# A change to a kernel

A Trainium2 kernel in Tile. Each change is traced through the code before it is run; then its result is given, and at the end why.

## The inputs

The reference program's inputs, by name, type and shape:

~~~text
x: float32 [16, 128, 32, 32]
L0_conv_w_qkv: float32 [1536, 128]
L0_conv_b_qkv: float32 [1536]
L0_conv_w_out: float32 [128, 512]
L0_conv_b_out: float32 [128]
L1_conv_w1: float32 [128, 128, 3, 3]
L1_conv_w2: float32 [128, 128, 3, 3]
L1_conv_gamma1: float32 [128]
L1_conv_beta1: float32 [128]
L1_conv_gamma2: float32 [128]
L1_conv_beta2: float32 [128]
~~~

## The kernel

This version passes the check below. Parts that the changes do not touch are left out, as marked.

~~~python
from contextlib import ExitStack, nullcontext
import concourse.bass as bass
import concourse.tile as tile
from concourse import bass_isa, mybir
from concourse.bass import ts
from concourse.masks import make_identity
from concourse._compat import with_exitstack
F32 = mybir.dt.float32
BF16 = mybir.dt.bfloat16
AF = mybir.ActivationFunctionType
ALU = mybir.AluOpType
AX = mybir.AxisListType
PSUM = bass.MemoryType.PSUM
NH = 4
A_LEVELS = 15.0
W_LEVELS = 7.0
LANED = ((0, 2, slice(0, 64)), (1, 4, slice(64, 96)), (3, 4, slice(96, 128)))
BN_EPS = 1e-5
ALPHA_EPS = 1e-12
MAGIC = 12582912.0
FACTOR = 24.0
SUM_LIMIT = 1e20
SUM_RATIO = 8.0
def general_attention(nc, tc, xt, wqkv_sb, bqkv_sb, bv_bc, wo_sb, bo_sb, ident):
    P = 128
    B = len(xt)
    C, N = xt[0].shape
    HALF = 512
    NHF = N // HALF
    NCH = N // P
    IPH = HALF // P
    qscale = float(C) ** -0.5
    with ExitStack() as ph:
        pool = lambda name, bufs, **kw: ph.enter_context(tc.tile_pool(name=name, bufs=bufs, **kw))
# ... lines 35 to 44 left out
        def project_qk(b, h, part):
            which, hf = divmod(part, NHF)
            if part == 0:
                qk[b, h] = [
                    qkp.tile([P, N], F32, tag=f"qk{w}", name=f"qk{w}_{b}_{h}") for w in range(2)
                ]
            ps = ps_m.tile([P, HALF], F32, tag="mm", name=f"psqk_{b}_{h}_{part}")
# ... lines 52 to 60 left out
        def project_v(b, j):
            if j == 0:
                vs[b] = vp.tile([P, NCH, NH * P], F32, tag="v", name=f"v_{b}")
            ps = ps_m.tile([P, NH * P], F32, tag="mm", name=f"psv_{b}_{j}")
            nc.tensor.matmul(
                ps,
                lhsT=xt[b][:, ts(j, P)],
                rhs=wqkv_sb[:, 2].rearrange("p h o -> p (h o)"),
                start=True,
                stop=True,
            )
            nc.vector.tensor_tensor(vs[b][:, j, :], ps, bv_bc, ALU.add)
        def softmax(b, h, c):
            q, k = qk[b, h]
            ps = ps_s.tile([P, N], F32, tag="s", name=f"pss_{b}_{h}_{c}")
            for m in range(NHF):
                nc.tensor.matmul(
                    ps[:, ts(m, HALF)],
                    lhsT=q[:, ts(c, P)],
                    rhs=k[:, ts(m, HALF)],
                    start=True,
                    stop=True,
                )
            nmax = smp.tile([P, 1], F32, tag="nmax", name=f"nmax_{b}_{h}_{c}")
            nc.vector.tensor_reduce(nmax, ps, AX.X, ALU.max, negate=True)
            e = ep.tile([P, N], F32, tag="e", name=f"e_{b}_{h}_{c}")
            rsum = smp.tile([P, 1], F32, tag="rsum", name=f"rsum_{b}_{h}_{c}")
            nc.scalar.activation(e, ps, AF.Exp, bias=nmax, accum_out=rsum)
            rinv = smp.tile([P, 1], F32, tag="rinv", name=f"rinv_{b}_{h}_{c}")
            nc.vector.reciprocal(rinv, rsum)
            nc.gpsimd.tensor_scalar(e, e, rinv, 1.0, ALU.mult, ALU.mult)
            return e
        def transpose(b, h, c, e):
            hf, i = divmod(c, IPH)
            if i == 0:
                pts[b, h, hf] = ptp.tile([P, NCH, HALF], F32, tag="pt", name=f"pt_{b}_{h}_{hf}")
            pt = pts[b, h, hf]
            for g in range(NCH // 4):
                ps = ps_t.tile([P, 4, P], F32, tag="t", name=f"pst_{b}_{h}_{c}_{g}")
                for r in range(4):
                    nc.tensor.transpose(ps[:, r, :], e[:, ts(4 * g + r, P)], ident)
                dst = pt[:, 4 * g : 4 * g + 4, ts(i, P)]
                if g % 2 == 0:
# ... lines 104 to 106 left out
        def attend(b, h, hf):
            if (h, hf) == (0, 0):
                ots[b] = otp.tile([P, NH, N], F32, tag="ot", name=f"ot_{b}")
            pt = pts.pop((b, h, hf))
            ps = ps_m.tile([P, HALF], F32, tag="mm", name=f"psa_{b}_{h}_{hf}")
            for j in range(NCH):
                nc.tensor.matmul(
                    ps,
                    lhsT=vs[b][:, j, ts(h, P)],
# ... lines 116 to 120 left out
        def project_out(b, hf):
            ps = ps_m.tile([P, HALF], F32, tag="mm", name=f"pso_{b}_{hf}")
            for h in range(NH):
                nc.tensor.matmul(
                    ps,
                    lhsT=wo_sb[:, h, :],
                    rhs=ots[b][:, h, ts(hf, HALF)],
                    start=(h == 0),
                    stop=(h == NH - 1),
                )
            dst = xt[b][:, ts(hf, HALF)]
            nc.vector.scalar_tensor_tensor(dst, ps, bo_sb, dst, ALU.add, ALU.add)
        later = {}
        def at(step, fn, *args):
            later.setdefault(step, []).append((fn, args))
        for part in range(2 * NHF):
            project_qk(0, 0, part)
        for j in range(NCH):
# ... lines 139 to 141 left out
        step = 0
        while step < n_steps or later:
            if step < n_steps:
# ... lines 145 to 150 left out
                if (h, c) == (NH - 1, NCH - 1):
                    for hf in range(NHF):
                        at(step + 4 + hf, project_out, b, hf)
                if hi + 1 < len(heads) and c % 2 == 0:
# ... lines 155 to 160 left out
def fast_path(
    nc, tc, x, xturned, wqk, wvo, bo, bnp, x1d, y1d, out, bo_sb, bnp_sb, quad, wq, sc, flag, conv_weights,
    constants,
):
    P = 128
    B, C, N = x.shape
    HALF = 512
    NHF = N // HALF
    NCH = N // P
    Q = 32
    W = 32
    H = N // W
    NTAP = 9
    RPH = HALF // W
    NPAD = 3
    qscale = float(C) ** -0.5
    outer = ExitStack()
    keep = outer.enter_context(tc.tile_pool(name="keep", bufs=1))
    padp = outer.enter_context(tc.tile_pool(name="pad", bufs=1))
    qtp = outer.enter_context(tc.tile_pool(name="qt", bufs=2))
    sums = keep.tile([P, B * NH, N // Q], F32, name="sums")
    ones = sums[:, 0 : 2 * P // (N // Q), :].rearrange("p g k -> p (g k)")
    nc.gpsimd.memset(ones, 1.0)
    STATS = nc.vector.BN_STATS_DIM
    early = [keep.tile([P, (B - 1) * NHF, STATS], F32, name="early")]
    late = [keep.tile([P, 3 + 3 * STATS], F32, name="late")]
    nc.gpsimd.memset(late[0][:, 0:1], float((B - 1) * N))
    gb2 = [keep.tile([P, 2], F32, name=f"gb2_{n}") for n in range(3)]
    counted = [0]
    AWAY = range(0, B - 1)
    ys = [None if b in AWAY else keep.tile([P, N], F32, name=f"y{b}") for b in range(B)]
    pads = []
    for i in range(NPAD):
        t = padp.tile([P, H + 2, W + 2], BF16, name=f"pad{i}")
        nc.gpsimd.memset(t, 0.0)
        pads.append(t)
    def quantize(b, src, scale, bias, r0=0, r1=H):
        cut = slice(r0 * W, r1 * W)
        t = qtp.tile([P, (r1 - r0) * W], F32, tag="qt", name="qt")
        if b == B - 1 and scale == A_LEVELS and r1 == H:
            nc.vector.tensor_scalar(t, src[:, cut], scale, 0.0, ALU.mult, ALU.max)
        else:
            nc.scalar.activation(t, src[:, cut], AF.Relu, bias=bias, scale=scale)
        nc.vector.tensor_scalar(t, t, A_LEVELS, MAGIC, ALU.min, ALU.add)
        into = pads[b % NPAD][:, r0 + 1 : r1 + 1, 1 : W + 1]
        t = t.rearrange("p (h w) -> p h w", w=W)
        if b == B - 1:
            return nc.vector.tensor_scalar(into, t, MAGIC, FACTOR, ALU.subtract, ALU.mult)
        return nc.vector.tensor_scalar(into, t, MAGIC, None, ALU.subtract)
    def place(n, b, i):
        if b < B - 1:
            return early[n][:, b * NHF + i, :]
        k = 3 + i * STATS
        return late[n][:, k : k + STATS]
    def gather(n):
        nc.vector.bn_aggr(late[n][:, 1:3], early[n].rearrange("p g s -> p (g s)"))
        nc.vector.tensor_scalar(
            late[n][:, 2:3], late[n][:, 2:3], float((B - 1) * N), None, ALU.mult
        )
    def conv(pool, tag, b, n, r, rows=RPH, group=None, after=None):
        ps = pool.tile([P, rows, W], F32, tag=tag, name=f"psc{n}_{b}_{r}")
        for tap in range(NTAP):
            dy, dx = divmod(tap, 3)
            last = nc.tensor.matmul(
                ps,
                lhsT=wq[n][:, tap, :],
# ... lines 227 to 230 left out
        ps = ps.rearrange("p h w -> p (h w)")
        if group is not None:
            with tc.issue_after(after) if after else nullcontext():
                nc.vector.bn_stats(place(n, b, group), ps)
        nc.scalar.copy(ys[b][:, r * W : (r + rows) * W], ps)
        return last
    def statistics(b, n):
        for hf in range(NHF):
            last = nc.vector.bn_stats(place(n, b, hf), ys[b][:, ts(hf, HALF)])
        return last
    gs = keep.tile([P, 2], F32, name="gs")
    be = keep.tile([P, 2], F32, name="be")
    eps = keep.tile([P, 1], F32, name="eps")
    STEP = 128.0
    cleared = nc.gpsimd.memset(eps, BN_EPS)
    down = keep.tile([P, 1], BF16, name="down")
    wsum = keep.tile([P, P], BF16, name="wsum")
    excess = keep.tile([P, 3], F32, name="excess")
    nc.gpsimd.memset(down, -STEP)
    own_lane = keep.tile([P, P // Q], F32, name="own_lane")
    nc.gpsimd.memset(own_lane, 0.0)
    for i in range(P // Q):
        nc.gpsimd.memset(own_lane[ts(i, Q), i : i + 1], 1.0)
    ss = keep.tile([P, 2], F32, name="ss")
    def bn_constants():
        for n, mult in enumerate((A_LEVELS, 1.0)):
            over = 1.0 / FACTOR if n == 0 else 1.0
            gamma, beta = bnp_sb[:, 2 * n : 2 * n + 1], bnp_sb[:, 2 * n + 1 : 2 * n + 2]
            nc.vector.tensor_scalar(gs[:, n : n + 1], gamma, sc[n], mult * over, ALU.mult, ALU.mult)
            shift = STEP if n == 0 else 0.0
            nc.vector.tensor_scalar(be[:, n : n + 1], beta, mult, shift, ALU.mult, ALU.add)
            nc.vector.tensor_scalar(ss[:, n : n + 1], sc[n], sc[n], over * over, ALU.mult, ALU.mult)
        for part in range(3):
            k = 4 + 2 * part
            nc.vector.tensor_scalar(gb2[part][:, 0:1], bnp_sb[:, k : k + 1], sc[1], None, ALU.mult)
            nc.vector.tensor_copy(gb2[part][:, 1:2], bnp_sb[:, k + 1 : k + 2])
    def bn_params(n, stats=None, gb=None):
        counted[0] += 1
        new = lambda what, k=1: keep.tile([P, k], F32, name=f"{what}{counted[0]}")
        mv = new("mv", 2)
        gamma, beta = (gs[:, n : n + 1], be[:, n : n + 1]) if gb is None else (gb[:, 0:1], gb[:, 1:2])
        nc.vector.bn_aggr(mv, late[n] if stats is None else stats)
        mean, var = mv[:, 0:1], mv[:, 1:2]
        rt = new("rt")
        nc.scalar.activation(rt, var, AF.Sqrt, bias=eps, scale=ss[:, n : n + 1])
        v = new("v")
        nc.vector.tensor_scalar(v, var, ss[:, n : n + 1], BN_EPS, ALU.mult, ALU.add)
        r = new("r")
        nc.vector.reciprocal(r, rt)
        t = new("t")
        nc.vector.tensor_scalar(t, r, r, v, ALU.mult, ALU.mult)
        nc.vector.tensor_scalar(t, t, -0.5, 1.5, ALU.mult, ALU.add)
        scale, bias = new("scale"), new("bias")
        nc.vector.tensor_scalar(scale, r, t, gamma, ALU.mult, ALU.mult)
        nc.vector.scalar_tensor_tensor(
            bias, mean, scale, beta, ALU.mult, ALU.subtract, reverse1=True
        )
        return scale, bias
    ext = keep.tile([P, 2, B], F32, name="ext")
    def sums_range(b):
        flat = sums[:, b * NH : (b + 1) * NH, :].rearrange("p g k -> p (g k)")
        nc.vector.tensor_reduce(ext[:, 0, b : b + 1], flat, AX.X, ALU.min)
        nc.vector.tensor_reduce(ext[:, 1, b : b + 1], flat, AX.X, ALU.max)
    def check_sums():
        sums_range(B - 1)
        bad = keep.tile([P, 1], F32, name="bad")
        even = keep.tile([P, B], F32, name="even")
# ... lines 298 to 304 left out
        worst = keep.tile([P, 1], F32, name="worst")
        nc.gpsimd.partition_all_reduce(worst, bad, P, bass_isa.ReduceOp.max)
        return worst
    with ExitStack() as ph:
        pool = lambda name, bufs, **kw: ph.enter_context(tc.tile_pool(name=name, bufs=bufs, **kw))
# ... lines 310 to 326 left out
        PH = P // 2
        TOP, BOTTOM = slice(0, PH), slice(PH, P)
        LANES = (TOP, BOTTOM)
        NK = NCH // 2
# ... lines 331 to 336 left out
        LAST = len(heads) - 1
        def product(out_, lhsT, rhs, start=True, stop=True):
            with tc.issue_after(pe[0]) if pe else nullcontext():
                done = nc.tensor.matmul(out_, lhsT=lhsT, rhs=rhs, start=start, stop=stop)
            pe[:] = [done.ins]
            return done
        lane = [0]
        def halves(out_, lhsT, rhs, start=True, stop=True):
            for t in (lane[0], 1 - lane[0]):
                done = product(out_[LANES[t]], lhsT(t), rhs, start, stop)
            return done
        def load(b, queue=nc.sync):
            xt[b] = xp.tile([P, N], F32, tag="x", name=f"x{b}")
            queue.dma_start(out=xt[b], in_=x[b])
        wqk_sb = once.tile([P, NH, 2 * P + 1], F32, tag="rows", name="wqk_sb")
        wvo_sb = once.tile([P, NH, 2 * P + 1], F32, tag="tiles", name="wvo_sb")
        xt[0] = xp.tile([P, N], F32, tag="x", name="x0")
        nc.sync.dma_start(out=wqk_sb[0 : P // 2, 0], in_=wqk[0 : P // 2, 0])
        nc.scalar.dma_start(out=wqk_sb[P // 2 :, 0], in_=wqk[P // 2 :, 0])
        for hf in range(NHF):
            for i, queue in enumerate((nc.sync, nc.scalar)):
                half = (ts(i, P // 2), ts(hf, HALF))
                queue.dma_start(out=xt[0][half], in_=x[0][half])
        def load_turned(b, j, queue=nc.sync):
            xts[b, j] = xtp.tile([P, 7, 2, PH], F32, tag="xt", name=f"xt_{b}_{j}")
            queue.dma_start(out=xts[b, j][:, 0:4], in_=xturned[b, j])
        def load_rest(behind):
            with tc.issue_after(behind):
                nc.scalar.dma_start(out=wqk_sb[:, 1:], in_=wqk[:, 1:])
                nc.scalar.dma_start(out=bo_sb, in_=bo)
                nc.scalar.dma_start(out=bnp_sb, in_=bnp)
                load_turned(0, 1)
                nc.sync.dma_start(out=wvo_sb, in_=wvo)
        def warm_up(n):
            for _ in range(n):
                product(unread, ones[:, 0:P], ones)
        at_sb = once.tile([P, NH, P], F32, name="at_sb")
        au_sb = once.tile([P, NH], F32, name="au_sb")
        bt_sb = once.tile([P, NH, P], F32, name="bt_sb")
        wb_sb = once.tile([P, 7, 2, PH], F32, name="wb_sb")
        bl_sb = once.tile([P, 2, P], F32, name="bl_sb")
        bo2_sb = once.tile([P, 1], F32, name="bo2_sb")
        def fold_a(h):
            wq_h, wk_h, bq_h = wqk_sb[:, h, 0:P], wqk_sb[:, h, P : 2 * P], wqk_sb[:, h, 2 * P :]
            if h == 0:
                ps = ps_m.tile([P, P], F32, tag="mm", name=f"ps_a_{h}")
                bias = ps_a.tile([P, 1], F32, tag="a1", name="ps_a_bias")
            else:
                ps = ps_s.tile([P, P + 1], F32, tag="s", name=f"ps_a_{h}")
                bias = ps[:, P:]
            product(ps[:, 0:P], wq_h, wk_h)
            product(bias, wk_h, bq_h)
            nc.vector.tensor_scalar(at_sb[:, h, :], ps[:, 0:P], qscale, None, ALU.mult)
            folded = nc.vector.tensor_scalar(au_sb[:, h : h + 1], bias, qscale, None, ALU.mult)
            if h == 0:
                with tc.issue_after(folded.ins):
                    load_turned(0, 0)
        def differences(v):
            nc.vector.tensor_tensor(v[:, S2], v[:, S3], v[:, A22], ALU.subtract)
            nc.vector.tensor_tensor(
                v[:, S1 : S4 + 1],
                v[:, A11 : A12 + 1],
                v[:, S2 : S2 + 1].to_broadcast([P, 2, *v.shape[2:]]),
                ALU.add,
            )
        def turned_differences(b, j):
            v = xts[b, j]
            nc.vector.tensor_tensor(v[:, S3], v[:, S3], v[:, A11], ALU.subtract)
            differences(v)
        def fold_b():
            ps = ps_m.tile([P, NH, P], F32, tag="mm", name="ps_b")
            for h in range(NH):
                product(ps[:, h, :], wvo_sb[:, h, 0:P], wvo_sb[:, h, P : 2 * P])
            nc.scalar.copy(bt_sb, ps)
        def place_b():
            for a in range(2):
                nc.scalar.copy(
                    wb_sb[:, 2 * a : 2 * a + 2],
                    bt_sb[:, :, LANES[a]].rearrange("p (q c) o -> p c q o", c=2),
                )
            nc.vector.tensor_tensor(wb_sb[:, S3], wb_sb[:, S3], wb_sb[:, A11], ALU.subtract)
            differences(wb_sb)
            nc.scalar.copy(bl_sb, bt_sb[:, 2:4])
            nc.vector.tensor_tensor(
                bl_sb[:, 0, BOTTOM], bt_sb[:, 2, BOTTOM], bt_sb[:, 2, TOP], ALU.subtract
            )
        def fold_bo():
            ps = ps_s.tile([P, 1], F32, tag="s", name="ps_bo")
            for h in range(NH):
                product(
                    ps,
                    wvo_sb[:, h, P : 2 * P],
                    wvo_sb[:, h, 2 * P :],
                    start=(h == 0),
                    stop=(h == NH - 1),
                )
            nc.vector.tensor_tensor(bo2_sb, ps, bo_sb, ALU.add)
        def project_u(g, hf, ps=None):
            b, h = heads[g]
            if hf == 0:
                us[g] = up.tile([P, N], F32, tag="u", name=f"u_{g}")
            if ps is None:
                ps = ps_m.tile([P, HALF], F32, tag="mm", name=f"psu_{g}_{hf}")
# ... lines 440 to 450 left out
        def project_v(k, pool_, tag):
            b = B - 1
            ps = pool_.tile([P, 2, 2 * P], F32, tag=tag, name=f"psv_{k}")
# ... lines 454 to 456 left out
            if k == 0:
                vlast.append(zp.tile([P, NK, 7, 2, PH], F32, tag="z", name="vlast"))
# ... lines 459 to 464 left out
        def keys_of(b, h, k):
            if b == B - 1 and h >= 2:
                return vlast[0][:, k, :, h - 2]
            return xts[b, k // 2][:, :, k % 2]
        def score(ps, b, g, j, queries, cut=slice(0, HALF)):
            halves(ps[:, cut], lambda t: xt[b][:, ts(2 * j + t, PH)], us[g][:, queries])
        def mix(e):
            nc.vector.tensor_tensor(e[:, T3], e[:, B12], e[:, B22], ALU.add)
            nc.vector.tensor_tensor(
                e[:, T1 : T2 + 1 : T2 - T1], e[:, B12 : B11 + 1], e[:, B11 : T3 + 1 : T3 - B11], ALU.subtract
            )
            return nc.vector.tensor_tensor(e[:, T4], e[:, T2], e[:, B21], ALU.add)
        def scores(g, k):
            b, h = heads[g]
            e = es[g, k] = ep.tile([P, 7, HALF], F32, tag="e", name=f"e_{g}_{k}")
            tiles = ((0, 1), (1, 1), (0, 0), (1, 0))
            for i, (c, m) in enumerate(tiles[2:] + tiles[:2] if (g, k) == (0, 0) else tiles):
                ps = ps_s.tile([P, HALF], F32, tag="s", name=f"pss_{g}_{k}_{i}")
# ... lines 483 to 489 left out
            if k == 0:
                sides[g] = esp.tile([P, NHF, HALF], F32, tag="es", name=f"es_{g}")
# ... lines 492 to 494 left out
        def attend(g, k):
            b, h = heads[g]
            e, v = es.pop((g, k)), keys_of(b, h, k)
            if k == 0:
                psa[g] = [
                    ps_a.tile([P, HALF], F32, tag=f"a{i}", name=f"psa_{g}_{i}") for i in range(4)
# ... lines 501 to 516 left out
        def evacuate(g):
            evs[g] = [evp.tile([P, HALF], F32, tag=f"s{i}", name=f"ev_{g}_{i}") for i in range(4)]
            for i in (1, 3, 2):
                nc.scalar.copy(evs[g][i], psa[g][i])
        def evacuate_rest(g):
            with tc.issue_after(stepped[0]):
                nc.scalar.copy(evs[g][0], psa.pop(g)[0])
        def combine(g, part):
            sa, sb, s3, sd = evs[g]
            if part == 0:
                y = avs[g, "y"] = evp.tile([P, HALF], F32, tag="y", name=f"y_{g}")
# ... lines 528 to 537 left out
            elif part == 2:
                with tc.issue_after(stepped[3]):
                    nc.scalar.copy(sa[BOTTOM], y[BOTTOM])
                avs[g] = avp.tile([P, N], F32, tag="av", name=f"av_{g}")
# ... lines 542 to 544 left out
        def quadrant_sums(total):
            n = total.shape[1] // Q
            part = smp.tile([P, n], F32, tag=f"part{n}", name="part")
            nc.vector.tensor_reduce(
                part,
                total.rearrange("p (k c) -> p k c", c=Q),
                AX.X,
                ALU.add,
                apply_transpose=True,
            )
            return part
        def sum_up(g):
            with tc.issue_after(combined[g + 1, 0]) if g + 1 < LAST else nullcontext():
                sides[g] = quadrant_sums(sides[g].rearrange("p a n -> p (a n)"))
        def inverse_sums(g, part, cut):
            n = (cut.stop - cut.start) // Q
            rinv = sums[:, g, cut.start // Q : cut.stop // Q]
            if g == LAST:
                ps = ps_m.tile([P, n], F32, tag="mm", name=f"psr_{g}_{cut.start}")
# ... lines 564 to 567 left out
            else:
                side = smp.tile([Q, P // Q, n], F32, tag="side", name=f"side_{g}")
                for a in range(P // Q):
                    nc.vector.tensor_copy(side[:, a, :], part[ts(a, Q), :])
                total = smp.tile([Q, n], F32, tag="total", name=f"total_{g}")
# ... lines 573 to 578 left out
            rb = rbp.tile([P, N], F32, tag="rb", name=f"rb_{g}")[:, cut]
            nc.vector.transpose(rb, rinv.unsqueeze(2).to_broadcast([P, n, Q]))
            return rb
        def normalise(g):
# ... lines 583 to 593 left out
            if h % 2 == 0:
                zs[b, h // 2] = zp.tile([P, 7, HALF], F32, tag="z", name=f"z_{b}_{h}")
# ... lines 596 to 604 left out
        def project_plain(g, m):
# ... lines 606 to 608 left out
            ps = pool_.tile([P, HALF], F32, tag=tag, name=f"pso_{g}_{m}")
            halves(ps, lambda t: bt_sb[:, h, LANES[t]], av[:, ts(m, HALF)])
            if h == 0:
                if m == 0:
                    avs["first"] = stp.tile([P, N], F32, tag="y", name=f"first_{b}")
                nc.scalar.copy(avs["first"][:, ts(m, HALF)], ps)
            else:
                if m == 0:
                    accs[b] = accp.tile([P, N], F32, tag="acc", name=f"acc_{b}")
                own = pjp.tile([P, HALF], F32, tag=("sa", "sb")[m], name=f"own_{m}")
# ... lines 619 to 622 left out
        def project_out(b, bank):
# ... lines 624 to 629 left out
            ps = ps_m.tile([P, HALF], F32, tag="mm", name=f"pso_{b}_{bank}")
# ... lines 631 to 642 left out
            if b not in pjs:
                names = ("sa", "sb", "s3", "sd", "y", "s2")
                pjs[b] = [pjp.tile([P, HALF], F32, tag=n, name=f"{n}_{b}") for n in names]
# ... lines 646 to 658 left out
        def gather_out(b, part):
# ... lines 660 to 668 left out
            else:
                pjs.pop(b)
                acc = accs[b] = accp.tile([P, N], F32, tag="acc", name=f"acc_{b}")
# ... lines 672 to 675 left out
        GROUPS = [(0, HALF), (HALF, 3 * N // 4), (3 * N // 4, N)]
        FIRST_UNIT = [0, NCH, NCH + NCH // 2, 2 * NCH]
        units, totals = {}, {}
        def group_unit(u):
            i = max(k for k in range(len(GROUPS)) if FIRST_UNIT[k] <= u)
            wide = HALF // (GROUPS[i][1] - GROUPS[i][0])
            return i, [wide * (u - FIRST_UNIT[i]) + m for m in range(wide)]
        def score_unit(u):
            b, h = heads[LAST]
            if u % 4 == 0:
                units[u // 4] = ep.tile([P, 7, HALF], F32, tag="e", name=f"e_{LAST}_{u}")
            e = units[u // 4][:, u % 4]
            i, keys = group_unit(u)
            ps = ps_s.tile([P, HALF], F32, tag="s", name=f"pss_{LAST}_{u}")
            n = HALF // len(keys)
            for m, key in enumerate(keys):
                score(ps, b, LAST, key, slice(*GROUPS[i]), slice(m * n, (m + 1) * n))
            exps[:] = [nc.scalar.activation(e, ps, AF.Exp).ins]
        def attend_unit(u):
# ... lines 695 to 700 left out
            if u == FIRST_UNIT[i]:
                psa[LAST, i] = ps_a.tile([P, HALF], F32, tag=f"a{i}", name=f"psa_{LAST}_{i}")[:, 0:n]
            elif u == FIRST_UNIT[i] + 1:
                if i == 0:
                    sides[LAST] = esp.tile([P, NHF, HALF], F32, tag="es", name=f"es_{LAST}")
                elif i == 2:
                    avs[LAST] = avp.tile([P, N], F32, tag="av", name=f"av_{LAST}")
# ... lines 708 to 726 left out
            elif u + 1 == FIRST_UNIT[i + 1]:
                if i == 0:
                    avs["last"] = stp.tile([P, N], F32, tag="y", name=f"y_{LAST}")
# ... lines 730 to 732 left out
        def normalise_group(i):
            b, h = heads[LAST]
            x1 = accs[b]
            cut = slice(*GROUPS[i])
            rb = inverse_sums(LAST, sides.pop((LAST, i)), cut)
            nc.vector.tensor_tensor(rb, avs.pop((LAST, i)), rb, ALU.mult)
            nc.vector.tensor_tensor(x1[:, cut], x1[:, cut], rb, ALU.add)
            done = quantize(b, x1, A_LEVELS, 0.0, cut.start // W, cut.stop // W)
            quantized[:] = [done.ins]
            if i == len(GROUPS) - 1:
                nc.sync.dma_start(out=x1d[b], in_=x1)
        filters = once.tile([P, 6, 3, P], BF16, name="filters")
        taps1 = wq[0].rearrange("p (y x) o -> p y x o", x=3)
        D = H // 4
        PAIRS = ((1, 2), (3, 4), (0, 5))
        works, ms = {}, {}
        def transform_weights():
            g0, g1, g2 = (taps1[:, y] for y in range(3))
            scaled = lambda to, tap, by: nc.vector.tensor_scalar(to, tap, by, None, ALU.mult)
            fused = lambda to, tap, by, other: nc.vector.scalar_tensor_tensor(
                to, tap, by, other, ALU.mult, ALU.add
            )
            with tc.issue_after(sums_added[0]):
# ... lines 756 to 764 left out
        def transform_rows(b):
            pad = pads[b % NPAD]
            works[b] = once.tile([P, 6, D, W + 2], BF16, tag="rows", name=f"rows_{b}")
# ... lines 768 to 771 left out
            t = once.tile([P, H + H // 2, row], BF16, tag="tiles", name=f"parts_{b}")
# ... lines 773 to 776 left out
            twos = parts.rearrange("p (i r) w -> p i (r w)", r=2)
            fused = lambda to, x_, by, y_: nc.vector.scalar_tensor_tensor(
                to, x_, by, y_, ALU.mult, ALU.add
            )
            nc.vector.tensor_tensor(steps2, pad[:, 2 : H + 2], pad[:, 0:H], ALU.subtract)
            fused(twos, fours(pad[:, 0:H], 1), -4.0, fours(pad[:, 2 : H + 2], 1))
            odd, even = twos[:, :, 0:row], twos[:, :, row : 2 * row]
            nc.vector.tensor_tensor(works[b][:, 2], even, odd, ALU.add)
            nc.vector.tensor_tensor(works[b][:, 3], even, odd, ALU.subtract)
            inner = fours(steps2, 1)
            fused(works[b][:, 4], inner[:, :, 0:row], 2.0, inner[:, :, row:])
            fused(works[b][:, 5], inner[:, :, 0:row], -2.0, inner[:, :, row:])
            fused(ends, fours(steps2, 0), -4.0, fours(steps2, 2))
        def rows_of(b, k):
            if k in (0, 5):
                ends = works[b][:, 0:2].rearrange("p k i w -> p (k i w)")
                return ends.rearrange("p (i r w) -> p i r w", r=2, w=W + 2)[:, :, k // 5]
            return works[b][:, k + 1]
        def rows_product(b, pair):
            ps = ps_m.tile([P, 2, D, W], F32, tag="mm", name=f"psw_{b}_{pair}")
            for i, k in enumerate(PAIRS[pair]):
                for dx in range(3):
                    halves(
# ... lines 800 to 805 left out
            if pair != 1:
                ms[b, pair] = qtp.tile([P, 2, 2, D * W], F32, tag="qt", name=f"m_{b}_{pair}")
# ... lines 808 to 810 left out
        def rows_output(b):
            inner, outer_ = ms.pop((b, 0)), ms.pop((b, 2))[:, 0]
            if b in AWAY:
                ys[b] = stp.tile([P, N], F32, tag="y", name=f"y_{b}")
            both = once.tile([P, 2, 2, D * W], F32, tag="tiles", name=f"both_{b}")
            nc.vector.tensor_tensor(both[:, 0], inner[:, :, 0], inner[:, :, 1], ALU.add)
            nc.vector.tensor_tensor(both[:, 1], inner[:, :, 0], inner[:, :, 1], ALU.subtract)
            y = ys[b].rearrange("p (i r w) -> p r i w", r=4, w=W)
            flat = lambda t: t.rearrange("p (i w) -> p i w", w=W)
            first, second = (lambda d: flat(both[:, d, 0])), (lambda d: flat(both[:, d, 1]))
            ends = inner[:, 0]
            fused = lambda to, d, by: nc.vector.scalar_tensor_tensor(
                to, second(d), by, first(d), ALU.mult, ALU.add
            )
            fused(y[:, 1], 1, 2.0)
# ... lines 826 to 836 left out
        def first_statistics(b):
            statistics(b, 0)
            if b in AWAY:
                nc.sync.dma_start(out=y1d[b - AWAY.start], in_=ys[b])
        def first_conv(r, rows, group):
            with tc.issue_after(attended[0]):
                attended[:] = [conv(ps_s, "s", B - 1, 0, r, rows, group, quantized[0]).ins]
        def keep_clock():
            ps = ps_a.tile([P, HALF], F32, tag="a1", name="unread")
            flat = wq[0].rearrange("p t o -> p (t o)")
            with tc.issue_after(attended[0]):
                for _ in range(16):
                    nc.tensor.matmul(
                        ps, lhsT=wq[1][:, 0, :], rhs=flat[:, 0:HALF], start=True, stop=True
                    )
        def weigh():
            ps = ps_a.tile([P, 3], F32, tag="a3", name="excess_ps")
            for n, (_, step, cols) in enumerate(LANED):
                for i in range(step):
                    with tc.issue_after(attended[0]):
                        attended[:] = [
                            nc.tensor.matmul(
                                ps[i * P // step : (i + 1) * P // step, n : n + 1],
                                lhsT=wsum[:, cols], rhs=down, start=True, stop=True,
                            ).ins
                        ]
            nc.scalar.copy(excess, ps)
        def preload(table):
            last = units[2 * NCH // 4 - 1]
            nc.scalar.activation(keep.tile([P, 1], F32, name="unused"), last[:, 3, HALF - 1 :], table)
        def load_second():
            with tc.issue_after(exps[0]):
                load(1, nc.scalar)
        def late_bn_constants():
            with tc.issue_after(sums_added[0]):
                bn_constants()
                with nc.allow_low_precision(reason="sums of nine integers up to seven are exact"):
                    nc.vector.tensor_reduce(wsum, wq[1].rearrange("p t o -> p o t"), AX.X, ALU.add)
        later = {}
        def at(step, half, fn, *args):
            later.setdefault(2 * step + half, []).append((fn, args))
        def run(step, half):
            for fn, args in later.pop(2 * step + half, ()):
                fn(*args)
        unread = ps_a.tile([P, 2 * P], F32, tag="a0", name="unread")
        warm_up(3)
        fold_a(0)
        for hf in range(NHF):
            warm_up(1)
            ps = ps_a.tile([P, HALF], F32, tag=f"a{2 + hf}", name=f"psu_0_{hf}")
# ... lines 887 to 901 left out
        for g in range(LAST):
# ... lines 903 to 924 left out
            elif b == B - 1 and h < 2:
                for m, (step, half) in enumerate((((4, 1), (5, 1)), ((4, 1), (5, 0)))[h]):
                    at(end + step, half, project_plain, g, m)
            if h == NH - 1:
# ... lines 929 to 937 left out
            if h == 2 and b + 1 < B:
# ... lines 939 to 941 left out
                at(end + 6, 1, turned_differences, b + 1, 1)
        for k, (step, half) in enumerate(((8, 0), (8, 1), (9, 1), (10, 1))):
            at(n_steps - 12 + step, half, project_v, k, *((ps_m, "mm") if k in (0, 3) else (ps_s, "s")))
        at(n_steps + 2, 1, gather, 0)
        for step in range(n_steps):
# ... lines 947 to 981 left out
    with ExitStack() as ph:
        pool = lambda name, bufs, **kw: ph.enter_context(tc.tile_pool(name=name, bufs=bufs, **kw))
# ... lines 984 to 986 left out
        statp = pool("stat", 1)
        ps_c = pool("ps_c", 8, space=PSUM)
        STEPS = [step for _, step, _ in LANED]
        TILES = [B // step for step in STEPS]
        lanes = lambda step: [slice(i * P // step, (i + 1) * P // step) for i in range(step)]
        OWN = 3 + 3 * STATS
        early2, late2 = [], []
        for n, (_, step, _) in enumerate(LANED):
            early2.append(statp.tile([P, (B // step - 1) * NHF, STATS], F32, name=f"early2_{n}"))
            late2.append(statp.tile([P, OWN * step], F32, name=f"late2_{n}"))
            nc.gpsimd.memset(late2[n][:, 0:1], float((B // step - 1) * N))
        scale1, bias1 = bn_params(0)
        for lo, hi in ((0, 2), (2, 4), (4, 6), (6, 8), (8, 11), (11, len(AWAY))):
            back = resp.tile([P, hi - lo, N], F32, name=f"back{lo}")
# ... lines 1001 to 1004 left out
        for b in range(NPAD, B):
            pads2.append(padf.tile([P, H + 2, W + 2], BF16, name=f"padf{b}"))
# ... lines 1007 to 1010 left out
        for part in range(3):
            for p in range(TILES[part]):
                results[part, p] = ys[2 * p if not part else 2 * p + (1, 9)[part - 1]]
                t = x1[part, p] = resp.tile([P, N], F32, name=f"res_{part}_{p}")
                nc.sync.dma_start(out=t, in_=x1h[part][ts(p, P)])
        newest = {}
        PLAIN = range(B - 4, B)
        def following(engine):
            return tc.issue_after(newest[engine]) if engine in newest else nullcontext()
        def clear(b):
            flat = pads2[b].rearrange("p h w -> p (h w)")
            row, end = W + 3, (H + 2) * (W + 2)
            sides = flat[:, 2 * W + 3 : 2 * W + 3 + (H - 1) * (W + 2)]
            with following("DVE") if b >= NPAD else nullcontext():
                engine, level = (nc.gpsimd if b < NPAD else nc.vector), (0.0 if b in PLAIN else STEP)
                engine.memset(flat[:, 0:row], level)
                engine.memset(flat[:, end - row : end], level)
                engine.memset(sides.rearrange("p (h w) -> p h w", w=W + 2)[:, :, 0:2], level)
        def quantize2(b, r0=0, r1=H):
            if b >= NPAD:
                clear(b)
            t = steps.tile([P, (r1 - r0) * W], BF16, tag="steps", name="steps")
# ... lines 1033 to 1036 left out
            else:
                with following("ACT"):
                    done = nc.scalar.activation(t, y, AF.Identity, bias=bias1, scale=scale1)
                newest["ACT"] = done.ins
            into = pads2[b][:, r0 + 1 : r1 + 1, 1 : W + 1]
            if b in PLAIN:
                nc.vector.tensor_scalar(t, t, STEP, STEP + A_LEVELS, ALU.max, ALU.min)
                t = t.rearrange("p (h w) -> p h w", w=W)
                done = nc.vector.tensor_scalar(into, t, STEP, None, ALU.subtract)
            else:
                t = t.rearrange("p (h w) -> p h w", w=W)
                done = nc.vector.tensor_scalar(into, t, STEP, STEP + A_LEVELS, ALU.max, ALU.min)
            newest["DVE"] = done.ins
        def place2(part, p, i):
            if p < TILES[part] - 1:
                return early2[part][:, p * NHF + i, :]
            k = 3 + i * STATS
            return late2[part][:, k : k + STATS]
        def spread(part, lo, n):
            t, step = late2[part], 2
            while step <= STEPS[part]:
                place = lanes(step)
                for i in range(step):
                    x = t[place[i ^ 1], lo : lo + n]
                    nc.vector.tensor_tensor(t[place[i], lo + n : lo + 2 * n], x, x, ALU.max)
                step, n = 2 * step, 2 * n
        def gather2(part):
            t = late2[part]
            nc.vector.bn_aggr(t[:, 1:3], early2[part].rearrange("p g s -> p (g s)"))
            count = float((TILES[part] - 1) * N)
            nc.vector.tensor_scalar(t[:, 2:3], t[:, 2:3], count, None, ALU.mult)
        def pair_conv(part, p, r0, n_rows, group=None):
            ps = ps_c.tile([P, n_rows, W], F32, tag="c", name=f"psd{part}_{p}_{r0}")
            for tap in range(NTAP):
                dy, dx = divmod(tap, 3)
                for i, lane in enumerate(lanes(STEPS[part])):
                    nc.tensor.matmul(
                        ps[lane],
                        lhsT=wq[1][:, tap, LANED[part][2]],
                        rhs=pads2[STEPS[part] * p + i][:, r0 + dy : r0 + dy + n_rows, dx : dx + W],
                        start=(tap == 0),
                        stop=(tap == NTAP - 1),
                    )
            ps = ps.rearrange("p h w -> p (h w)")
            if group is not None:
                nc.vector.bn_stats(place2(part, p, group), ps)
            with nullcontext() if part else following("ACT"):
                to = results[part, p][:, r0 * W : (r0 + n_rows) * W]
                if STEPS[part] * p in PLAIN:
                    done = nc.scalar.copy(to, ps)
                else:
                    shift = excess[:, part : part + 1]
                    done = nc.scalar.activation(to, ps, AF.Identity, bias=shift)
            newest["ACT"] = done.ins
        def convolve(part, p):
            last = p == TILES[part] - 1
            ends = (0, RPH, H - 8, H) if last else (0, 8, RPH, H) if not part and p == 0 else (0, RPH, H)
            for i, (r0, r1) in enumerate(zip(ends, ends[1:])):
                pair_conv(part, p, r0, r1 - r0, i if last else None)
            if not last:
                for hf in range(NHF):
                    with nullcontext() if part else following("DVE"):
                        nc.vector.bn_stats(place2(part, p, hf), results[part, p][:, ts(hf, HALF)])
            if p == TILES[part] - 2:
                gather2(part)
        BY_DMA = [(0, p) for p in (1, 3, 5, 7)]
        waiting, added = [], []
        def finish(part, p, scale, bias, ends=(0, N)):
            y = results[part, p]
            for lo, hi in zip(ends, ends[1:]):
                some = y[:, lo:hi]
                if part == 2 and p == 0 and hi <= N // 2:
                    nc.vector.tensor_scalar(some, some, scale, bias, ALU.mult, ALU.add)
                elif len(ends) > 2 and p == 0:
                    nc.scalar.activation(some, some, AF.Identity, bias=bias, scale=scale)
                elif lo == 0:
                    nc.scalar.activation(y, y, AF.Identity, bias=bias, scale=scale)
                to = outh[part][ts(p, P), lo:hi]
                if (part, p) in BY_DMA:
                    nc.gpsimd.dma_start(out=x1[part, p], in_=y, accum_op=ALU.add)
                    waiting.append((to, x1[part, p]))
                    continue
                added[:] = [nc.vector.tensor_tensor(some, some, x1[part, p][:, lo:hi], ALU.add)]
                sends = [(to, some)]
                sends = waiting + sends if part else sends + waiting
                waiting.clear()
                for to, what in sends:
                    nc.sync.dma_start(out=to, in_=what)
        def parameters(part):
            if part < 2:
                spread(part, 0, OWN)
                return bn_params(1, late2[part], gb2[part])
            apart = statp.tile([P, STEPS[part], OWN], F32, name="apart")
            nc.vector.tensor_tensor(
                apart,
                late2[part][:, 0:OWN].unsqueeze(1).to_broadcast([P, STEPS[part], OWN]),
                own_lane.unsqueeze(2).to_broadcast([P, STEPS[part], OWN]),
                ALU.mult,
            )
            together = ps_c.tile([P, STEPS[part] * OWN], F32, tag="c", name="together")
            nc.tensor.matmul(
                together, lhsT=quad, rhs=apart.rearrange("p s k -> p (s k)"), start=True, stop=True
            )
            return bn_params(1, together, gb2[part])
        for b in range(NPAD):
            clear(b)
        for r0, r1 in ((0, 10), (10, RPH + 2), (RPH + 2, H)):
            for b in range(2):
                quantize2(b, r0, r1)
        AHEAD = 7
# ... lines 1147 to 1172 left out
def quantized_convs(nc, tc, xt, wq, sc, bnp_sb, out):
    P = 128
    B = len(xt)
    C, N = xt[0].shape
    HALF = 512
    NHF = N // HALF
    W = 32
    H = N // W
    NTAP = 9
    RPH = HALF // W
    with ExitStack() as ctx:
        const = ctx.enter_context(tc.tile_pool(name="bn", bufs=1))
        padp = ctx.enter_context(tc.tile_pool(name="pad", bufs=1))
        yp = ctx.enter_context(tc.tile_pool(name="y", bufs=1))
        tp = ctx.enter_context(tc.tile_pool(name="tmp", bufs=3))
        ps_c = ctx.enter_context(tc.tile_pool(name="ps_c", bufs=6, space=PSUM))
        pads = []
        for b in range(B):
            t = padp.tile([P, H + 2, W + 2], BF16, tag=f"pad{b}", name=f"pad{b}")
            nc.gpsimd.memset(t, 0.0)
            pads.append(t)
        def quantize(b, src, scale, bias):
            t = tp.tile([P, N], F32, tag="qt", name="qt")
            nc.scalar.activation(t, src, AF.Relu, bias=bias, scale=scale)
            nc.vector.tensor_scalar(t, t, A_LEVELS, MAGIC, ALU.min, ALU.add)
            nc.gpsimd.tensor_scalar(
                pads[b][:, 1 : H + 1, 1 : W + 1],
                t.rearrange("p (h w) -> p h w", w=W),
                MAGIC,
                1.0,
                ALU.subtract,
                ALU.mult,
            )
        def conv(b, n, stats):
            y = yp.tile([P, N], F32, tag=f"y{b}", name=f"y{n}_{b}")
            for hf in range(NHF):
                ps = ps_c.tile([P, RPH, W], F32, tag="c", name=f"psc{n}_{b}_{hf}")
                for tap in range(NTAP):
                    dy, dx = divmod(tap, 3)
                    r0 = hf * RPH + dy
                    nc.tensor.matmul(
                        ps,
                        lhsT=wq[n][:, tap, :],
# ... lines 1216 to 1220 left out
                nc.scalar.copy(y[:, ts(hf, HALF)], flat)
                nc.vector.bn_stats(stats[:, b * NHF + hf, :], flat)
            return y
        def bn_params(n, stats, mult):
            new = lambda what: const.tile([P, 1], F32, name=f"{what}{n}")
            mv = const.tile([P, 2], F32, name=f"mv{n}")
            nc.vector.bn_aggr(mv, stats.rearrange("p g s -> p (g s)"))
            mean, var = mv[:, 0:1], mv[:, 1:2]
            v = new("v")
            nc.vector.tensor_scalar(v, var, sc[n], sc[n], ALU.mult, ALU.mult)
            nc.vector.tensor_scalar(v, v, BN_EPS, None, ALU.add)
            rt = new("rt")
            nc.scalar.activation(rt, v, AF.Sqrt)
            r = new("r")
            nc.vector.reciprocal(r, rt)
            t = new("t")
            nc.vector.tensor_scalar(t, r, r, v, ALU.mult, ALU.mult)
            nc.vector.tensor_scalar(t, t, -0.5, 1.5, ALU.mult, ALU.add)
            nc.vector.tensor_tensor(r, r, t, ALU.mult)
            scale, bias = new("scale"), new("bias")
            nc.vector.tensor_scalar(scale, r, sc[n], bnp_sb[:, 2 * n : 2 * n + 1], ALU.mult, ALU.mult)
            nc.vector.tensor_scalar(t, mean, scale, None, ALU.mult)
            nc.vector.tensor_tensor(bias, bnp_sb[:, 2 * n + 1 : 2 * n + 2], t, ALU.subtract)
            if mult != 1.0:
                nc.vector.tensor_scalar(scale, scale, mult, None, ALU.mult)
                nc.vector.tensor_scalar(bias, bias, mult, None, ALU.mult)
            return scale, bias
        stats = [
            const.tile([P, B * NHF, nc.vector.BN_STATS_DIM], F32, name=f"stats{n}") for n in range(2)
        ]
        ys = []
        for b in range(B):
            quantize(b, xt[b], A_LEVELS, 0.0)
            ys.append(conv(b, 0, stats[0]))
        scale1, bias1 = bn_params(0, stats[0], A_LEVELS)
        y2 = []
# ... lines 1257 to 1260 left out
        for b in range(B):
            t = tp.tile([P, N], F32, tag="ot", name="ot")
# ... lines 1263 to 1283 left out
):
    nc = tc.nc
    B, C, N = x.shape
    P = 128
    assert C == P
    NTAP = 9
    Q = 32
    NCH = N // P
    const = ctx.enter_context(tc.tile_pool(name="const", bufs=1))
    bo_sb = const.tile([P, 1], F32, name="bo_sb")
    bnp_sb = const.tile([P, 10], F32, name="bnp_sb")
    ident = const.tile([P, P], F32, name="ident")
    quad = const.tile([P, P], F32, name="quad")
    qrow = const.tile([P, Q], F32, name="qrow")
    def constants(after_pool, after_vector):
        with tc.issue_after(after_pool):
            make_identity(nc, ident)
        with tc.issue_after(after_vector):
            nc.vector.tensor_tensor(qrow, ident[:, 0:Q], ident[:, Q : 2 * Q], ALU.add)
            nc.vector.tensor_tensor(qrow, qrow, ident[:, 2 * Q : 3 * Q], ALU.add)
            nc.vector.tensor_tensor(qrow, qrow, ident[:, 3 * Q : 4 * Q], ALU.add)
            for a in range(P // Q):
                nc.vector.tensor_copy(quad[:, ts(a, Q)], qrow)
    wq, sc = [], []
    for n in range(2):
        wq.append(const.tile([P, NTAP, P], BF16, name=f"wq{n}"))
        sc.append(const.tile([P, 1], F32, name=f"s{n}"))
    def conv_weights(n, wp, behind):
        cw = (cw1, cw2)[n]
        raw = wp.tile([P, NTAP * P], F32, tag="raw", name=f"raw{n}")
        with tc.issue_after(behind):
            nc.scalar.dma_start(out=raw, in_=cw.rearrange("i t o -> i (t o)"))
        pmax = wp.tile([P, 1], F32, name=f"pmax{n}")
        nc.vector.tensor_reduce(pmax, raw, AX.X, ALU.max, apply_absolute_value=True)
        alpha = wp.tile([P, 1], F32, name=f"alpha{n}")
        nc.gpsimd.partition_all_reduce(alpha, pmax, P, bass_isa.ReduceOp.max)
        nc.vector.tensor_scalar(alpha, alpha, ALPHA_EPS, None, ALU.add)
        ralpha = wp.tile([P, 1], F32, name=f"ralpha{n}")
# ... lines 1322 to 1329 left out
    flag = const.tile([1, 1], mybir.dt.int32, name="flag")
# ... lines 1331 to 1335 left out
    with tc.If(rerun > 0):
        with tc.tile_pool(name="xres", bufs=1) as xres:
            xt = []
            for b in range(B):
                t = xres.tile([P, N], F32, tag=f"x{b}", name=f"xg{b}")
                nc.scalar.dma_start(out=t, in_=x[b])
                xt.append(t)
            with tc.tile_pool(name="gen", bufs=1) as gen:
                wqkv_sb = gen.tile([P, 3, NH, P], F32, name="wqkv_sb")
                nc.scalar.dma_start(out=wqkv_sb, in_=wqkvT)
                wo_sb = gen.tile([P, NH, P], F32, name="wo_sb")
                nc.scalar.dma_start(out=wo_sb, in_=wvo[:, :, P : 2 * P])
                bqkv_sb = gen.tile([P, 3, NH], F32, name="bqkv_sb")
                nc.scalar.dma_start(out=bqkv_sb, in_=bqkv)
                bv_bc = gen.tile([P, NH * P], F32, name="bv_bc")
                nc.scalar.dma_start(out=bv_bc, in_=bv.broadcast_to([P, NH * P]))
                general_attention(nc, tc, xt, wqkv_sb, bqkv_sb, bv_bc, wo_sb, bo_sb, ident)
            natural = xres.tile([P, NTAP, P], BF16, name="natural")
# ... lines 1354 to 1368 left out
):
# ... lines 1370 to 1379 left out
    lanes = ((0, 2), (1, 4), (3, 4))
    order = np.concatenate([np.arange(lo, c, step) for lo, step in lanes])
    laid = {
# ... lines 1383 to 1399 left out
        "bnp": np.stack(
            [np.asarray(v) for v in bn]
            + [np.tile(np.asarray(v)[lo::step], step) for lo, step in lanes for v in bn[2:]],
# ... lines 1403 to 1407 left out
    for name, a in laid.items():
        a = np.ascontiguousarray(a)
        arrays[f"in_{name}_dram"] = a
        args.append(
            nc.dram_tensor(
# ... lines 1413 to 1415 left out
    args.append(nc.dram_tensor("x1_dram", (b, c, h * w), F32, kind="Internal").ap())
    args.append(nc.dram_tensor("y1_dram", (15, c, h * w), F32, kind="Internal").ap())
    args.append(nc.dram_tensor("out_0_dram", (b, c, h * w), F32, kind="ExternalOutput").ap())
# ... lines 1419 to 1423 left out
~~~

## The check

Each version is built for the chip and then run in the instruction-level simulator with its race detector on. The run must end, and the outputs must be finite and agree with the reference within bounds. A version can fail by a data race, a semaphore race, a deadlock, NaN or inf, wrong values, a read of memory that it has not written, or a refusal by the build. The simulator fills memory that was never written with NaN and refuses most reads of bytes that still belong to an earlier tile. Tile gives a tile its slot at its first write; tiles of one tag take their slots in the order in which the code first writes them, while other ready work may be reordered; a deadlock over slots is found when the kernel is built.

## Change 1, to the kernel above

~~~diff
--- before.py
+++ after.py
@@ -186,6 +186,7 @@
     late = [keep.tile([P, 3 + 3 * STATS], F32, name="late")]
     nc.gpsimd.memset(late[0][:, 0:1], float((B - 1) * N))
     gb2 = [keep.tile([P, 2], F32, name=f"gb2_{n}") for n in range(3)]
+    newton = [keep.tile([P, 2], F32, name=f"newton_{n}") for n in range(4)]
     counted = [0]
     AWAY = range(0, B - 1)
     ys = [None if b in AWAY else keep.tile([P, N], F32, name=f"y{b}") for b in range(B)]
@@ -247,10 +248,6 @@
     wsum = keep.tile([P, P], BF16, name="wsum")
     excess = keep.tile([P, 3], F32, name="excess")
     nc.gpsimd.memset(down, -STEP)
-    own_lane = keep.tile([P, P // Q], F32, name="own_lane")
-    nc.gpsimd.memset(own_lane, 0.0)
-    for i in range(P // Q):
-        nc.gpsimd.memset(own_lane[ts(i, Q), i : i + 1], 1.0)
     ss = keep.tile([P, 2], F32, name="ss")
     def bn_constants():
         for n, mult in enumerate((A_LEVELS, 1.0)):
@@ -264,11 +261,15 @@
             k = 4 + 2 * part
             nc.vector.tensor_scalar(gb2[part][:, 0:1], bnp_sb[:, k : k + 1], sc[1], None, ALU.mult)
             nc.vector.tensor_copy(gb2[part][:, 1:2], bnp_sb[:, k + 1 : k + 2])
-    def bn_params(n, stats=None, gb=None):
+        for k, gamma in enumerate([gs[:, 0:1]] + [gb[:, 0:1] for gb in gb2]):
+            nc.vector.tensor_scalar(newton[k][:, 0:1], gamma, -0.5, None, ALU.mult)
+            nc.vector.tensor_scalar(newton[k][:, 1:2], gamma, 1.5, None, ALU.mult)
+    def bn_params(n, stats=None, part=None):
         counted[0] += 1
         new = lambda what, k=1: keep.tile([P, k], F32, name=f"{what}{counted[0]}")
         mv = new("mv", 2)
-        gamma, beta = (gs[:, n : n + 1], be[:, n : n + 1]) if gb is None else (gb[:, 0:1], gb[:, 1:2])
+        beta = be[:, 0:1] if part is None else gb2[part][:, 1:2]
+        step = newton[0 if part is None else part + 1]
         nc.vector.bn_aggr(mv, late[n] if stats is None else stats)
         mean, var = mv[:, 0:1], mv[:, 1:2]
         rt = new("rt")
@@ -279,12 +280,12 @@
         nc.vector.reciprocal(r, rt)
         t = new("t")
         nc.vector.tensor_scalar(t, r, r, v, ALU.mult, ALU.mult)
-        nc.vector.tensor_scalar(t, t, -0.5, 1.5, ALU.mult, ALU.add)
+        centre = new("centre")
+        nc.vector.tensor_scalar(centre, mean, r, -1.0, ALU.mult, ALU.mult)
+        nc.vector.tensor_scalar(t, t, step[:, 0:1], step[:, 1:2], ALU.mult, ALU.add)
         scale, bias = new("scale"), new("bias")
-        nc.vector.tensor_scalar(scale, r, t, gamma, ALU.mult, ALU.mult)
-        nc.vector.scalar_tensor_tensor(
-            bias, mean, scale, beta, ALU.mult, ALU.subtract, reverse1=True
-        )
+        nc.vector.tensor_scalar(scale, r, t, None, ALU.mult)
+        nc.vector.tensor_scalar(bias, t, centre, beta, ALU.mult, ALU.add)
         return scale, bias
     ext = keep.tile([P, 2, B], F32, name="ext")
     def sums_range(b):
@@ -845,7 +846,7 @@
             ps = ps_a.tile([P, HALF], F32, tag="a1", name="unread")
             flat = wq[0].rearrange("p t o -> p (t o)")
             with tc.issue_after(attended[0]):
-                for _ in range(16):
+                for _ in range(13):
                     nc.tensor.matmul(
                         ps, lhsT=wq[1][:, 0, :], rhs=flat[:, 0:HALF], start=True, stop=True
                     )
@@ -1118,6 +1119,8 @@
                     continue
                 added[:] = [nc.vector.tensor_tensor(some, some, x1[part, p][:, lo:hi], ALU.add)]
                 sends = [(to, some)]
+                if part == 1:
+                    sends = [(to[:, ts(hf, HALF)], some[:, ts(hf, HALF)]) for hf in range(NHF)]
                 sends = waiting + sends if part else sends + waiting
                 waiting.clear()
                 for to, what in sends:
@@ -1125,19 +1128,14 @@
         def parameters(part):
             if part < 2:
                 spread(part, 0, OWN)
-                return bn_params(1, late2[part], gb2[part])
-            apart = statp.tile([P, STEPS[part], OWN], F32, name="apart")
-            nc.vector.tensor_tensor(
-                apart,
-                late2[part][:, 0:OWN].unsqueeze(1).to_broadcast([P, STEPS[part], OWN]),
-                own_lane.unsqueeze(2).to_broadcast([P, STEPS[part], OWN]),
-                ALU.mult,
-            )
+                return bn_params(1, late2[part], part)
             together = ps_c.tile([P, STEPS[part] * OWN], F32, tag="c", name="together")
-            nc.tensor.matmul(
-                together, lhsT=quad, rhs=apart.rearrange("p s k -> p (s k)"), start=True, stop=True
-            )
-            return bn_params(1, together, gb2[part])
+            for i, lane in enumerate(lanes(STEPS[part])):
+                nc.tensor.matmul(
+                    together[:, ts(i, OWN)],
+                    lhsT=quad[lane, :], rhs=late2[part][lane, 0:OWN], start=True, stop=True,
+                )
+            return bn_params(1, together, part)
         for b in range(NPAD):
             clear(b)
         for r0, r1 in ((0, 10), (10, RPH + 2), (RPH + 2, H)):
~~~

### Trace

**Step 1. Hunks in order.**
- H1: four new `keep` tiles `newton_0..3`, [128, 2] fp32.
- H2: `own_lane` and its five GpSimd memsets are removed.
- H3: `bn_constants` writes `newton[k]` from `gs[:, 0:1]` and `gb2[*][:, 0:1]`; `bn_params` takes `part` in place of `gb`.
- H4: the Newton step is rewritten with a new tile `centre`; `scale` and `bias` come from `tensor_scalar`.
- H5: `keep_clock` issues 13 matmuls instead of 16, PSUM tag `a1`.
- H6: `finish` splits the part-1 output DMA into `NHF` pieces of `HALF` columns.
- H7: `parameters(2)` drops `apart`; one K=128 matmul into `together` (pool `ps_c`, tag `c`) becomes four K=32 matmuls.

**Step 2. H1 and H3, who writes `newton`.**
The new loop sits at the end of `bn_constants`, after the lines that write `gs[:, 0:1]` and `gb2[part][:, 0:1]`. k=0 reads `gs[:, 0:1]`, k=1..3 read `gb2[0..2]`. Both columns of each `newton[k]` are written. The reader is `step = newton[0 if part is None else part + 1]`: `bn_params(0)` takes 0, parts 0, 1, 2 take 1, 2, 3. `bn_params(0)` is called in the second phase, where the old code read `gs` and `be` from the same function, so the new writes are traced ahead of it and Tile orders them. `beta = be[:, 0:1]` for `part is None` equals the old `be[:, n:n+1]` at n=0, the only printed call without `part`. Each tile holds 8 bytes per partition, so no space sum is needed.

**Step 3. H2.** The only printed reader of `own_lane` was the `apart` product, removed in H7. No wait depends on the memsets: `cleared` is the `eps` memset, which stays.

**Step 4. H4, the algebra.**
Old: t' = 1.5 − 0.5·r²v; scale = r·t'·γ; bias = β − mean·scale.
New: `t = r*r*v`; `centre = -mean*r`; then t = t·(−0.5γ) + 1.5γ = γ·t'. `scale = r*t` = r·γ·t'. `bias = t*centre + beta` = β − mean·r·γ·t'. The two agree up to fp32 rounding.
Operands: every pointer scalar is an fp32 [128, 1] SBUF slice starting at partition 0, so two pointer scalars share a dtype. The Vector neighbours form read-after-write chains (`r` → `centre`, `t` → `t` → `scale`, `bias`); these are tile dependencies, for which Tile emits semaphores. `centre` gets a fresh name through `counted`.

**Step 5. H5.** The 13 matmuls each write the whole of `unread` with `start=True, stop=True`, and nothing reads it. Only timing changes.

**Step 6. H6.** With N = 1024, hf=0 slices columns 0:512 and hf=1 slices 512:1024 of `to` and `some`. This fits when part 1 is finished with `ends=(0, N)`; narrower ends would put the second slice past the range. The calls of `finish` are in lines left out, so nothing is concluded from them. With the default ends the two DMAs cover the same bytes as before, disjointly, and both follow the add into `some`.

**Step 7. H7, shapes and values.**
`STEPS[2] = 4`, so `lanes(4)` = 0:32, 32:64, 64:96, 96:128. `OWN = 3 + 3*STATS`; even at STATS = 6 this is 21 columns, and `together` is 84 fp32 = 336 bytes per partition, inside one 2 KiB bank.

| i | `lhsT`, `rhs` partitions | output partitions | output columns (OWN = 21) |
|---|---|---|---|
| 0 | 0:32 | 0:128 | 0:21 |
| 1 | 32:64 | 0:128 | 21:42 |
| 2 | 64:96 | 0:128 | 42:63 |
| 3 | 96:128 | 0:128 | 63:84 |

`quad[p, o]` is 1 where p ≡ o mod 32, from the sums in `constants`. So `together[o, i*OWN + k] = late2[2][32i + o%32, k]`, which is what the masked product over `apart` gave. `late2[2][:, 0:OWN]` is written by the memset, `gather2` and three `bn_stats`, the same bytes the old code read. Both operands start on the same partition, one of 0/32/64/96, as the Trainium skill, "TensorE: Matmul & The Clock Gate", requires for a row tile position.

**Step 8. H7, written-bits.** Could one `start=True` spoil another trip's columns? Each one clears the bits of the bank on all four quadrants, but not the data. Every matmul is a complete group on its own columns, and nothing accumulates afterwards. All 84 columns are written before `bn_aggr` reads them. The values survive, provided the writes do not overlap in time.

**Step 9. H7, neighbours on TensorE.**
Are the four writes kept apart? Each trip has K=32 and a different start partition, so the four run in row tiles (0,0), (32,0), (64,0), (96,0). The same TensorE page states that matmuls in distinct row groups run concurrently, starting a few nanoseconds apart; they start and end in program order, but overlap in between. All four write partitions 0:128 of one tile, hence one bank and all four quadrants in common.
The Trainium skill, "PSUM — Partial Sum Buffer", states that different column tiles may share a bank, that different row tiles may not access one bank at the same time, that software must synchronise them, and that such writes raise the collision error at four or more fp32 columns per matmul. Here `OWN` is at least 6 columns.
What orders them? The loop holds no wait. The outputs `ts(i, OWN)` are disjoint, and the inputs are only read. Tile gives two TensorE instructions queue order alone, and queue order does not make one finish before the next starts. The inputs of all four trips come from the same full-partition `bn_stats` writes, so they become ready together and trip 1 issues straight behind trip 0.
Shared-bank matmuls of the passing code such as those of `pair_conv`, `weigh` and `halves` differ in kind: they write `ps[lane]` with full-partition operands, which are column tiles. The old single matmul had K=128 and no partner. No printed line separates trips 0 and 1, and `parameters(2)` lies on the fast path. This is a PSUM bank conflict between row tiles.

**Step 10. After the loop.** `bn_aggr(mv, together)` has one PSUM input on Vector and depends on the four writes through the tile. `together` takes one of eight `c` slots, as before, so slot use is unchanged.

**Step 11. Weighing.** H1 to H5 close on printed lines, and the values of H7 are right in isolation. H6 depends on unseen calls and gives no finding. The remaining fault is Step 9: four row-tile writes into the one bank of `together` with nothing but queue order between them, present on every schedule. The builder could refuse the form earlier, but the printed operands meet the stated tile-position rule. The forecast is that the build succeeds and the race detector reports a PSUM bank conflict at the second matmul of the new loop.

Verdict before the run: it fails with a data race (chance of passing: 22 in 100).

### Result

The version failed with a data race.

~~~text
PsumBankConflict: PSUM bank conflict (core 0): PE WRITE(together_14315) and the earlier PE WRITE(together_14315) both use PSUM bank 4, partitions 0-31, and nothing orders them: the earlier instruction is PE instruction #7547 and engine PE is only synchronized with PE instructions through #7546. PSUM collision: two Tensor Engine matmuls from different row tiles (stationary operands at SBUF partitions 0 and 32, tiling mode 32x128) write the same PSUM bank quadrant (partitions 0-127 and 0-127) without ordering. The PE array runs different row tiles of one tiling mode concurrently; on trn2 this is NRT error 1004 (PSUM_COLLISION) at 4 or more fp32 columns per matmul and silently wrong sums at 1-2 columns.
Prior Instruction I-14316 :  PE Matmult wait:S[DVE_49]>=2721 out=[dt.float32@together_14315_set:[[84, 128], [1, 21]]] in=[dt.float32@late2_2_12948_set:[[84, 32], [1, 21]], dt.float32@quad_61_set:[[128, 32], [1, 128]]] start_tensor_calc=True stop_tensor_calc=True tile_size=(32, 128) tile_position=(0, 0) 
Current Instruction I-14317 :  PE Matmult out=[dt.float32@together_14315_set+21:[[84, 128], [1, 21]]] in=[dt.float32@late2_2_12948_set+2688:[[84, 32], [1, 21]], dt.float32@quad_61_set+4096:[[128, 32], [1, 128]]] start_tensor_calc=True stop_tensor_calc=True tile_size=(32, 128) tile_position=(32, 0) 
~~~

## Trying a fix

Step 9 found it: I-14316 and I-14317 are trips 0 and 1, row tiles at partitions 0 and 32, both in bank 4 of `together_14315`. Each row tile needs its own PSUM tile; copies then join the four in `late2[2]`, whose 84 columns already suit `bn_aggr`.

~~~diff
--- before.py
+++ after.py
@@ -1130,11 +1130,13 @@
                 spread(part, 0, OWN)
                 return bn_params(1, late2[part], part)
-            together = ps_c.tile([P, STEPS[part] * OWN], F32, tag="c", name="together")
+            together = []
             for i, lane in enumerate(lanes(STEPS[part])):
+                together.append(ps_c.tile([P, OWN], F32, tag="c", name=f"together_{i}"))
                 nc.tensor.matmul(
-                    together[:, ts(i, OWN)],
-                    lhsT=quad[lane, :], rhs=late2[part][lane, 0:OWN], start=True, stop=True,
+                    together[i], lhsT=quad[lane, :], rhs=late2[part][lane, 0:OWN], start=True, stop=True,
                 )
-            return bn_params(1, together, part)
+            for i in range(STEPS[part]):
+                nc.vector.tensor_copy(late2[part][:, ts(i, OWN)], together[i])
+            return bn_params(1, late2[part], part)
         for b in range(NPAD):
             clear(b)
~~~

Four live tiles of tag `c` take four of the eight slots, so no two row tiles share a bank. The first copy overwrites columns 0:21, which all four matmuls read; Tile makes it wait for them. No SBUF tile is added, and the copies depend on nothing later, so a slot deadlock is unlikely. The left-out calls and a fault hidden behind the conflict remain the risk. Chance of passing: 88 in 100.

The patched version passed the check.

The pass shows that the bank conflict is gone and that the outputs agree with the reference within the bounds of the check; the patched version was not run on a chip. A PSUM tile for each row tile is one cure, not the only one: a wait between the matmuls would separate them too. The patch cures the fault: the row tiles stay free to overlap. It gives up the single `together` that `bn_aggr` read directly: four Vector copies now come first, and the one into columns 0:21 waits for all four matmuls.

## Why change 1 failed

The rule that decides is from the Trainium skill, "PSUM — Partial Sum Buffer": different row tiles may not access one bank at the same time, software must synchronise them, and disjoint columns do not help. Before the change one 128-partition matmul wrote all of `together`, so it had no partner. The failing version is open to the same fault on the chip: at 21 fp32 columns per matmul, that page gives the collision error where the writes of two row tiles meet in one bank and quadrant. No run on a chip is shown.

The trace in hindsight. Step 9 decided it, by the real cause. Step 7 took `STATS = 6` unprinted; the message confirms 21 columns and a row of 84, and the patched version bears out its values, since it keeps the four 32-partition products and passes. Step 8's case, four groups in one bank, is not run to the end. Step 6 rested on left-out calls of `finish`; the patched version keeps that split, so the slices fit in the simulator. It also keeps `newton`, `centre`, the 13 matmuls and the removal of `own_lane`, which agrees with Steps 2 to 5 for the check, though no run tested these hunks alone. The doubt in Step 11 about an earlier refusal is settled: the build accepted the loop.

To carry over. When matmuls run in different row tiles, as when one 128-partition matmul is split by the start partitions of `lhsT` and `rhs`, check whether any two with no wait between them write the same PSUM bank and 32-partition quadrant. Disjoint columns and queue order do not separate row tiles of one tiling mode there.
